# A change to a kernel

A Trainium2 kernel in Tile. Each change is traced through the code before it is run; then its result is given, and at the end why.

## The inputs

From the reference program:

~~~python
kernel_name = 'mk_prb_d1_jaxref_r4_b4dbb0'
~~~

The reference program's inputs, by name, type and shape:

~~~text
L0_attn_x: float32 [2, 1024, 512]
L0_attn_Wq: float32 [512, 512]
L0_attn_bq: float32 [512]
L0_attn_Wk: float32 [128, 512]
L0_attn_bk: float32 [128]
L0_attn_Wv: float32 [128, 512]
L0_attn_bv: float32 [128]
L0_attn_Wo: float32 [512, 512]
L0_attn_bo: float32 [512]
L0_attn_qn_w: float32 [32]
L0_attn_kn_w: float32 [32]
L0_attn_scale: float32 []
L0_ffn_W_gate: float32 [16, 512]
L0_ffn_W_qkv: float32 [1536, 512]
~~~

## The kernel

This version passes the check below. Parts that the changes do not touch are left out, as marked.

~~~python
import math
from contextlib import ExitStack
import concourse.bass as bass
import concourse.tile as tile
from concourse import mybir
from concourse._compat import with_exitstack
from concourse.masks import make_identity
F32 = mybir.dt.float32
F32R = mybir.dt.float32r
I32 = mybir.dt.int32
AF = mybir.ActivationFunctionType
ALU = mybir.AluOpType
AX = mybir.AxisListType
PSUM = bass.MemoryType.PSUM
DRAM = bass.MemoryType.DRAM
B, S, D = 2, 1024, 512
H, KV, HD = 16, 4, 32
NA = 784
WIN = 64
NBLK = B * S // 128
LN_EPS = 1e-5
RMS_EPS = 1e-8
MASK_FILL = -10000.0
INV_SQRT_HD = 1.0 / math.sqrt(HD)
SCORE_LIMIT = 60.0
VALUE_LIMIT = 1e6
ORDER = [1, 3, 0, 2]
class Fused:
    def __init__(self, ctx, tc, a):
        self.ctx, self.tc, self.nc, self.a = ctx, tc, tc.nc, a
    def constants(self):
        nc, tc, a = self.nc, self.tc, self.a
        k = self.k = self.ctx.enter_context(tc.tile_pool(name="keep", bufs=1))
        self.dr = self.ctx.enter_context(tc.tile_pool(name="dram", bufs=1, space=DRAM))
        self.ident = k.tile([128, 128], F32, name="ident")
        make_identity(nc, self.ident)
        self.ones = k.tile([128, 128], F32, name="ones")
        nc.gpsimd.memset(self.ones, 1.0)
        self.ecol = k.tile([128, 4, 8, 4], F32, name="ecol")
        nc.gpsimd.memset(self.ecol, 0.0)
        for c in range(4):
            nc.gpsimd.memset(self.ecol[:, c, :, c : c + 1], 1.0)
        self.sel = k.tile([128, 4, 128], F32R, name="sel")
        with tc.tile_pool(name="tmp", bufs=1) as tmp:
            selz = tmp.tile([128, 4, 128], F32, name="selz")
            nc.gpsimd.memset(selz, 0.0)
            nc.gpsimd.affine_select(
                selz.rearrange("p c (t j) -> p c t j", t=4),
                selz.rearrange("p c (t j) -> p c t j", t=4),
                pattern=[[-1, 4], [-32, 4], [0, 32]],
                compare_op=ALU.not_equal,
                fill=1.0,
                base=0,
                channel_multiplier=1,
            )
            nc.gpsimd.tensor_copy(self.sel, selz)
        self.hrev = k.tile([128, 16], F32, name="hrev")
        for h in range(H):
            nc.gpsimd.memset(self.hrev[:, h : h + 1], float(H - h))
        self.kf = k.tile([96, B * S], F32R, name="kf")
        self.kvf = k.tile([128, NBLK, 2, HD], F32, name="kvf")
        self.va = k.tile([128, NBLK, KV * HD], F32, name="va")
        self.vs = k.tile([128, NBLK, KV * HD], F32, name="vs")
        self.qs0 = k.tile([96, 4, 512], F32R, name="qs0")
        self.early, self.nstack = {}, 0
        self.bo = k.tile([128, D], F32, name="bo")
        self.flag = k.tile([1, 1], I32, name="flag")
        self.qa = [self.dr.tile([(H + KV) * HD, B * S], F32, name=f"qa_{s}") for s in "hl"]
        self.qf = [self.dr.tile([H * HD, B * S], F32, name=f"qf_{s}") for s in "hl"]
    def split(self, h, l, x, eng):
        self.nc.scalar.copy(h, x)
        eng.tensor_tensor(l, x, h.bitcast(F32), ALU.subtract)
    def newton_rsqrt(self, pool, out, v, shape, name):
        nc = self.nc
        t = pool.tile(shape, F32, name=f"{name}_t")
        y = pool.tile(shape, F32, name=f"{name}_y")
        nc.scalar.activation(t, v, AF.Ln)
        nc.scalar.activation(y, t, AF.Exp, scale=-0.5)
        nc.vector.scalar_tensor_tensor(t, v, -0.5, y, ALU.mult, ALU.mult)
        nc.vector.tensor_tensor(t, t, y, ALU.mult)
        nc.vector.scalar_tensor_tensor(out, t, 1.5, y, ALU.add, ALU.mult)
    def projections(self):
        nc, tc, a = self.nc, self.tc, self.a
        nc.scalar.preload_act_table_set("natural_log_exp_and_others")
        with ExitStack() as c:
            w = c.enter_context(tc.tile_pool(name="wts", bufs=1))
            self.p = c.enter_context(tc.tile_pool(name="work", bufs=2))
            self.ps = c.enter_context(tc.tile_pool(name="ps", bufs=3, space=PSUM))
            self.pt = c.enter_context(tc.tile_pool(name="pt", bufs=2, space=PSUM))
# ... lines 90 to 98 left out
            for g in range(4):
# ... lines 100 to 110 left out
                for t in range(4):
                    self.ffn_kv(g, t, (0,) if last else (0, 1))
                    self.norm_qk(g, t)
                if g == 0:
# ... lines 115 to 127 left out
                self.transposes_qk(g, 4)
            self.early[ORDER[0], 0] = self.ffn_stack(ORDER[0], 0)
            for t in range(4):
                self.ffn_kv(3, t, (1,))
    def weights(self, pool, stage, name, n, eng, tag="sel"):
        h = pool.tile([128, 4, n], F32R, bufs=1, name=f"{name}_h")
        l = pool.tile([128, 4, n], F32R, bufs=1, name=f"{name}_l")
        for kc in range(4):
            raw = stage.tile([128, n], F32, tag=tag, bufs=5 if tag == "pf" else 2, name=f"{name}_r{kc}")
            self.nc.sync.dma_start(raw, self.a[name][kc * 128 : (kc + 1) * 128, :])
            self.split(h[:, kc, :], l[:, kc, :], raw, eng)
        return h, l
    def small_tables(self, w):
        nc, a = self.nc, self.a
        self.ba = w.tile([128, 768], F32, name="ba")
        nc.scalar.dma_start(self.ba, a["ba"].partition_broadcast(128))
        nc.scalar.dma_start(self.bo, a["bo"].partition_broadcast(128))
        qk = w.tile([128, 65], F32, name="qkw")
        nc.scalar.dma_start(qk, a["qks"].partition_broadcast(128))
        cs = w.tile([128, 2, 8, HD], F32, name="cs")
        nc.scalar.dma_start(cs, a["cs"])
        wv = w.tile([128, 2, 2, HD], F32, name="wv")
        nc.gpsimd.tensor_copy(wv[:, 0, 0, :], qk[:, 0:32])
        nc.gpsimd.tensor_scalar(wv[:, 1, 0, :], qk[:, 32:64], qk[:, 64:65], None, ALU.mult)
        for i in range(2):
            for e in range(2):
                nc.gpsimd.tensor_copy(wv[:, i, 1, e::2], wv[:, i, 0, 1 - e :: 2])
        self.rt = w.tile([128, 2, 2, 8, HD], F32, name="rt")
        for i in range(2):
            for j in range(2):
                nc.gpsimd.tensor_tensor(
                    self.rt[:, i, j],
                    cs[:, j],
# ... lines 161 to 163 left out
        pr = w.tile([128, 2, HD], F32, name="prw")
        nc.vector.tensor_tensor(pr, wv[:, :, 0, :], wv[:, :, 0, :], ALU.mult)
        nc.vector.tensor_tensor(pr, pr[:, :, :], pr[:, :, :], ALU.max)
        pm = w.tile([128, 2, HD // 2], F32, name="pmw")
        nc.vector.tensor_tensor(pm, pr[:, :, 0::2], pr[:, :, 1::2], ALU.max)
        pp = w.tile([128, HD // 2], F32, name="ppw")
        nc.vector.tensor_tensor(pp, pm[:, 0, :], pm[:, 1, :], ALU.mult)
        self.bnd = w.tile([128, 8], F32, name="bnd")
# ... lines 172 to 175 left out
        self.kmax = w.tile([128, NBLK], F32, name="kmax")
    def load_x(self, g):
        nc, a = self.nc, self.a
        self.xg[g] = []
        for t in range(4 * g, 4 * g + 4):
            xg = self.p.tile([128, D], F32, tag="xg", bufs=4, name=f"xg{t}")
            nc.sync.dma_start(xg, a["x"][t * 128 : (t + 1) * 128, :])
            self.xg[g].append(xg)
    def ln(self, g, batches=((0, 1, 2, 3),)):
        nc, p = self.nc, self.p
        xg = self.xg[g]
        for ts in batches:
            n = len(ts)
            st = p.tile([128, 4, 6], F32, name="bst")
            mv = p.tile([128, 4, 2], F32, name="mv")
            var = p.tile([128, 4], F32, name="var")
            rs = p.tile([128, 4], F32, name="rs")
# ... lines 193 to 201 left out
    def transposes_x(self, g):
        nc = self.nc
        xh = self.p.tile([128, 4, 512], F32R, tag="xh", name=f"xh{g}")
        xl = self.p.tile([128, 4, 512], F32R, tag="xl", name=f"xl{g}")
        for t in range(4):
            ps = self.pt.tile([128, 4, 128], F32, tag="tr", name=f"xt{g}_{t}")
# ... lines 208 to 214 left out
        self.xt[g] = (xh, xl)
    def product(self, out, terms):
        n = len(terms)
        for i, (lhs, rhs) in enumerate(terms):
            self.nc.tensor.matmul(out, lhsT=lhs, rhs=rhs, start=i == 0, stop=i == n - 1)
    def token_terms(self, g, t, wts, lo, n):
        xh, xl = self.xt[g]
        wh, wl = wts
        sl = slice(t * 128, (t + 1) * 128)
        r = []
        for kc in range(4):
            r += [
                (xh[:, kc, sl], wh[:, kc, lo : lo + n]),
                (xh[:, kc, sl], wl[:, kc, lo : lo + n]),
                (xl[:, kc, sl], wh[:, kc, lo : lo + n]),
            ]
        return r
    def qkv(self, g, t):
        nc, p = self.nc, self.p
        if t == 0:
            self.gl = p.tile([128, 4, H], F32, tag="gl", name=f"gl{g}")
            self.ss = p.tile([128, 4, 20], F32, tag="ss", name=f"ss{g}")
            self.qk = {}
        ps = self.ps.tile([128, 1024], F32, tag="pj", name=f"qkv{g}_{t}")
        self.product(ps[:, 0:512], self.token_terms(g, t, self.wa, 0, 512))
        self.product(ps[:, 512:NA], self.token_terms(g, t, self.wa, 512, NA - 512))
        qk = p.tile([128, 20, HD], F32, tag="qk", bufs=4, name=f"qk{g}_{t}")
# ... lines 242 to 248 left out
        sq = p.tile([128, 20, HD], F32, tag="sq", bufs=1, name=f"sq{g}_{t}")
        nc.scalar.activation(sq, qk, AF.Square)
        nc.vector.tensor_reduce(self.ss[:, t, :], sq, AX.X, ALU.add)
    def shift_v(self, g):
        nc = self.nc
        b0 = 4 * g + (0 if g % 2 else 1)
        b1 = 4 * g + 4
        nc.scalar.dma_start(self.vs[0:64, b0:b1], self.va[64:128, b0 - 1 : b1 - 1])
        nc.scalar.dma_start(self.vs[64:128, b0:b1], self.va[0:64, b0:b1])
    def rope(self, g, t):
# ... lines 259 to 261 left out
        ta = p.tile([128, 20, HD], F32, tag="ta", bufs=1, name=f"ta{g}_{t}")
        tb = p.tile([128, 20, HD], F32, tag="tb", bufs=1, name=f"tb{g}_{t}")
        for i, lo, n in ((0, 0, H), (1, H, KV)):
            hs = slice(lo, lo + n)
            def tab(j, sl):
                v = self.rt[:, i, j, pos, sl]
                return v.unsqueeze(1).broadcast_to([128, n, v.shape[-1]])
# ... lines 269 to 274 left out
    def rms(self, g):
        nc, p = self.nc, self.p
        v = p.tile([128, 4, 20], F32, name="rmv")
        self.rr = p.tile([128, 4, 20], F32, tag="rr", name=f"rr{g}")
        nc.vector.tensor_scalar(v, self.ss, 1.0 / HD, RMS_EPS, ALU.mult, ALU.add)
        self.newton_rsqrt(p, self.rr, v, [128, 4, 20], "rm")
    def norm_qk(self, g, t):
        qk = self.qk[t]
        self.nc.vector.tensor_tensor(
            qk, qk, self.rr[:, t, :].unsqueeze(2).broadcast_to([128, 20, HD]), ALU.mult
        )
    def gate(self, g):
        nc, p = self.nc, self.p
        sh = [128, 4, H]
        def bc(v):
            return v.unsqueeze(2).broadcast_to(sh)
        m = p.tile([128, 4], F32, name="gm")
        s = p.tile([128, 4], F32, name="gs")
        e = p.tile(sh, F32, name="ge")
        q = p.tile(sh, F32, name="gq")
        self.oh = p.tile([128, 4, 2, H], F32, tag="oh", name=f"oh{g}")
# ... lines 296 to 307 left out
    def ffn_kv(self, g, t, parts=(0, 1)):
        nc, p = self.nc, self.p
        i0, n = parts[0], len(parts)
        ps = self.ps.tile([128, 1024], F32, tag="pj", name=f"fkv{g}_{t}_{i0}")
        for j, i in enumerate(parts):
            self.product(ps[:, j * 512 : (j + 1) * 512], self.token_terms(g, t, self.wkv, i * 512, 512))
        tmp = p.tile([128, 2, H, HD], F32, tag="sel", bufs=2, name=f"ftmp{g}_{t}_{i0}")
# ... lines 315 to 323 left out
    def k_stack(self, g):
        nc, p = self.nc, self.p
        ks = p.tile([128, 4, 3, HD], F32, tag="ks", bufs=1, name=f"ks{g}")
# ... lines 327 to 330 left out
        sq = p.tile([128, 4, HD], F32, name="ksq")
        nc.vector.tensor_tensor(sq, src, src, ALU.mult)
        nc.vector.tensor_reduce(self.kmax[:, 4 * g : 4 * g + 4], sq, AX.X, ALU.add)
        ps = self.pt.tile([128, 512], F32, tag="tr", name=f"kst{g}")
# ... lines 335 to 339 left out
    def ffn_q(self, g, hc):
# ... lines 341 to 343 left out
        ps = self.ps.tile([128, 2, 512], F32, tag="pj", name=f"fq{g}_{hc}")
# ... lines 345 to 355 left out
    def stage_out(self, ps, dst, hc, n, g):
        nc = self.nc
        for i in range(n):
            h = self.p.tile([128, 512], F32R, tag="soh", name=f"soh{g}_{hc}_{i}")
            l = self.p.tile([128, 512], F32R, tag="sol", name=f"sol{g}_{hc}_{i}")
            self.split(h, l, ps[:, i, :], nc.vector)
            r, t = slice((hc + i) * 128, (hc + i + 1) * 128), slice(g * 512, (g + 1) * 512)
            nc.sync.dma_start(dst[0][r, t], h.bitcast(F32))
            nc.sync.dma_start(dst[1][r, t], l.bitcast(F32))
    def transposes_qk(self, g, hc):
        nc = self.nc
        n = 2 if hc < 4 else 1
        ps = self.ps.tile([128, 2, 512], F32, tag="pj", name=f"tqk{g}_{hc}")
        for i in range(n):
            for t in range(4):
                nc.tensor.transpose(
                    ps[:, i, t * 128 : (t + 1) * 128],
                    self.qk[t].rearrange("p h d -> p (h d)")[:, (hc + i) * 128 : (hc + i + 1) * 128],
                    self.ident,
                )
        self.stage_out(ps[:, :n, :], self.qa, hc, n, g)
    def q_bound(self):
        nc, p = self.nc, self.p
        wh, wl = self.wq
        acc = p.tile([128, 4, H], F32, name="qb")
        for kc in range(4):
            t = p.tile([128, H, HD], F32, tag="sq", bufs=1, name=f"qbt{kc}")
# ... lines 383 to 386 left out
        ps = self.pt.tile([128, 512], F32, tag="tr", name="qbp")
        for kc in range(4):
# ... lines 389 to 393 left out
    def v_bound(self):
        nc, b = self.nc, self.bnd
        t = self.p.tile([128, 4], F32, name="vb")
        for i, (lo, src) in enumerate(((640, self.wa), (512, self.wkv))):
            w = src[0][:, :, lo : lo + (512 if i else 128)].bitcast(F32)
            nc.vector.tensor_reduce(t[:, 0:1], w, AX.XY, ALU.max)
            nc.vector.tensor_reduce(t[:, 1:2], w, AX.XY, ALU.min)
            nc.vector.tensor_scalar(t[:, 1:2], t[:, 1:2], -1.0, None, ALU.mult)
            nc.vector.tensor_tensor(t[:, 0:1], t[:, 0:1], t[:, 1:2], ALU.max)
            nc.vector.tensor_scalar(b[:, 3 + i : 4 + i], t[:, 0:1], D / VALUE_LIMIT, None, ALU.mult)
        bv = self.ba[:, 640:768]
        nc.vector.tensor_reduce(t[:, 0:1], bv, AX.X, ALU.max)
        nc.vector.tensor_reduce(t[:, 1:2], bv, AX.X, ALU.min)
        nc.vector.tensor_scalar(t[:, 1:2], t[:, 1:2], -1.0, None, ALU.mult)
        nc.vector.tensor_tensor(t[:, 0:1], t[:, 0:1], t[:, 1:2], ALU.max)
        nc.vector.scalar_tensor_tensor(b[:, 3:4], t[:, 0:1], 1.0 / VALUE_LIMIT, b[:, 3:4], ALU.mult, ALU.add)
    def decide(self):
        nc, p = self.nc, self.p
# ... lines 412 to 415 left out
        r = p.tile([128, 1], F32, name="bmax")
        nc.vector.tensor_reduce(r, b[:, 0:5], AX.X, ALU.max)
        ps = self.pt.tile([128, 512], F32, tag="tr", name="bmp")
        nc.tensor.transpose(ps[:1, :128], r, self.ident)
        m = p.tile([1, 1], F32, name="bmm")
        nc.vector.tensor_reduce(m, ps[:1, :128], AX.X, ALU.max)
        nc.vector.tensor_scalar(self.flag, m, 0.98, None, ALU.is_le)
    def fast(self):
        nc, tc, a = self.nc, self.tc, self.a
        with ExitStack() as c:
            self.f = c.enter_context(tc.tile_pool(name="f", reuse_waits="tile", bufs=2))
            self.fsc = c.enter_context(tc.tile_pool(name="fsc", reuse_waits="tile", bufs=3, space=PSUM))
            self.fnu = c.enter_context(tc.tile_pool(name="fnu", reuse_waits="tile", bufs=2, space=PSUM))
            self.fmi = c.enter_context(tc.tile_pool(name="fmi", reuse_waits="tile", bufs=1, space=PSUM))
            self.wo_h, self.wo_l = self.weights(self.f, self.f, "wo", D, nc.gpsimd, "pf")
            self.res, self.ys = {}, {}
            order = ORDER
            attn = [u for s in order for u in self.attn_units(s)]
            ffn = [u for s in order for u in self.ffn_units(s)]
            na, nf = len(attn), len(ffn)
            mix = []
            ia = 0
            for i, u in enumerate(ffn):
                mix.append(u)
                want = min(na, int((i + 1) * na / (0.8 * nf)))
                while ia < want:
                    mix.append(attn[ia])
                    ia += 1
            self.delayed = {}
            self.now = 0
            LAG = 2
            for i, u in enumerate(mix):
                self.now = i
                u[0]()
                for fn in self.delayed.pop(i, []):
                    fn()
                self.later(LAG, u[1])
            while self.delayed:
                self.now = min(self.delayed)
                for fn in self.delayed.pop(self.now):
                    fn()
    def later(self, n, fn):
        self.delayed.setdefault(self.now + n, []).append(fn)
    def load_stack(self, dst, src, rows, cols, order):
        for i, s in enumerate(order):
            self.nc.sync.dma_start(
                dst[i * 32 : (i + 1) * 32].bitcast(F32),
                src[s][rows, cols].rearrange("(h d) t -> d h t", d=HD),
            )
    def attn_units(self, s):
        return [self.attn_unit(s, *divmod(s, 2), c, u) for c in range(KV) for u in range(2)]
    def attn_unit(self, s, b, half, c, u):
        nc, f = self.nc, self.f
        box = {}
        head = half == 0 and u == 0
        def front():
            qs, ka = self.attn_stacks(s, c, u)
            pa = f.tile([128, 4, 4, 64], F32, tag="pa", bufs=3, name=f"pa{s}_{c}_{u}")
            for n in range(4):
                if n % 2 == 0:
                    sc = self.fsc.tile([128, 2, 256], F32, tag="sc", name=f"sa{s}_{c}_{u}_{n}")
                q0 = (4 * u + n) * 64
                k0 = max(0, q0 - (0 if half else 64))
                nc.tensor.matmul(
                    sc[:, n % 2, :].rearrange("p (h q) -> p h q", h=4),
                    lhsT=ka[:, 0, k0 : k0 + 128],
                    rhs=qs[:, :, n * 64 : n * 64 + 64],
                    start=True,
                    stop=True,
                )
                if n % 2:
                    nc.scalar.activation(
                        pa[:, n - 1 : n + 1].rearrange("p n h q -> p (n h q)"),
                        sc.rearrange("p n k -> p (n k)"),
                        AF.Exp,
                    )
            lo = 1 if head else 0
            m = pa[:, lo:].rearrange("p n h q -> p (n h) q")
            for sign, base in ((1, 64), (-1, 0)):
                nc.gpsimd.affine_select(
                    m, m, pattern=[[0, 16 - 4 * lo], [sign, 64]], compare_op=ALU.is_ge,
                    fill=0.0, base=base, channel_multiplier=-sign,
                )
            if head:
                nc.gpsimd.affine_select(
                    pa[:, 0], pa[:, 0], pattern=[[0, 4], [1, 64]], compare_op=ALU.is_ge,
                    fill=0.0, base=0, channel_multiplier=-1,
                )
            box["pa"] = pa
        def back():
            pa = box["pa"]
            if u == 0:
                self.numa = self.fnu.tile([128, 512], F32, tag="nu", name=f"na{s}_{c}")
                if c == 0:
                    self.dena = self.fmi.tile([128, 512], F32, tag="den", name=f"da{s}")
            for n in range(4):
                q0 = (4 * u + n) * 64
                blk = b * 8 + half * 4 + q0 // 128
                v = self.va if n % 2 or q0 + half == 0 else self.vs
                for t in range(4):
                    nc.tensor.matmul(
                        self.numa[32 * t : 32 * t + 32, q0 : q0 + 64],
                        lhsT=v[:, blk, c * 32 : c * 32 + 32],
                        rhs=pa[:, n, t, :],
                        start=True,
                        stop=True,
                        skip_group_check=True,
                    )
            for t in range(4):
                nc.tensor.matmul(
                    self.dena[32 * t : 32 * t + 32, u * 256 : u * 256 + 256].rearrange(
                        "p (n q) -> p n q", n=4
                    ),
                    lhsT=self.ecol[:, c].rearrange("p a b -> p (a b)"),
                    rhs=pa[:, :, t, :],
                    start=c == 0 and u == 0,
                    stop=c == KV - 1 and u == 1,
                    skip_group_check=True,
                )
            if u == 1:
                nt = f.tile([128, 512], F32, tag="nta", bufs=4, name=f"nta{s}_{c}")
                nc.scalar.copy(nt, self.numa)
                if c == 0:
                    self.nta = []
                self.nta.append(nt)
                if c == KV - 1:
                    self.attn_end(s, self.dena, self.nta)
        return front, back
    def attn_stacks(self, s, c, u):
        f = self.f
        qs = f.tile([96, 4, 256], F32R, tag="qsa", bufs=3, name=f"qsa{s}_{c}_{u}")
        q0 = s * 512 + u * 256
        self.load_stack(qs, self.qa, slice(c * 128, (c + 1) * 128), slice(q0, q0 + 256), (0, 0, 1))
        if u == 0:
            k0, k1 = s * 512 - (64 if s % 2 else 0), s * 512 + 512
            ka = f.tile([96, 1, 576], F32R, tag="ka", name=f"ka{s}_{c}")
            self.load_stack(
                ka[:, :, : k1 - k0], self.qa, slice((H + c) * HD, (H + c + 1) * HD), slice(k0, k1), (0, 1, 0)
            )
            self.ka = ka
        return qs, self.ka
    def ffn_stack(self, s, c):
        if (s, c) in self.early:
            return self.early.pop((s, c))
        self.nstack += 1
        if self.nstack % 2:
            qs = self.qs0
        else:
            qs = self.f.tile([96, 4, 512], F32R, tag="qsf", bufs=1, name=f"qsf{s}_{c}")
        self.load_stack(
            qs, self.qf, slice(c * 128, (c + 1) * 128), slice(s * 512, (s + 1) * 512), (0, 0, 1)
        )
        return qs
    def attn_end(self, s, den, nta):
        nc, f = self.nc, self.f
        rec = f.tile([128, 512], F32, tag="pf", bufs=5, name=f"rec{s}")
        rh = f.tile([128, 512], F32R, tag="rh", bufs=1, name=f"rh{s}")
        rl = f.tile([128, 512], F32R, tag="rl", bufs=1, name=f"rl{s}")
        nc.vector.reciprocal(rec, den)
        self.split(rh, rl, rec, nc.vector)
        ath = f.tile([128, 4, 512], F32R, tag="ath", bufs=1, name=f"ath{s}")
        atl = f.tile([128, 4, 512], F32R, tag="atl", bufs=1, name=f"atl{s}")
        def scale(c):
            bc = self.fmi.tile([128, 512], F32, tag="mi", bufs=2, name=f"bc{s}_{c}")
            nc.tensor.matmul(bc, lhsT=self.sel[:, c, :], rhs=rh, start=True, stop=False)
            nc.tensor.matmul(bc, lhsT=self.sel[:, c, :], rhs=rl, start=False, stop=True)
            nc.vector.tensor_tensor(nta[c], nta[c], bc, ALU.mult)
            self.split(ath[:, c, :], atl[:, c, :], nta[c], nc.vector)
        def oproj(t):
            po = self.fmi.tile([128, 512], F32, tag="mi", bufs=2, name=f"po{s}_{t}")
            sl = slice(t * 128, (t + 1) * 128)
            terms = []
            for c in range(4):
                terms += [
                    (ath[:, c, sl], self.wo_h[:, c, :]),
                    (ath[:, c, sl], self.wo_l[:, c, :]),
                    (atl[:, c, sl], self.wo_h[:, c, :]),
                ]
            self.product(po, terms)
            r = f.tile([128, D], F32, tag="res", bufs=6, name=f"res{s}_{t}")
            row = (s * 4 + t) * 128
            nc.sync.dma_start(r, self.a["x"][row : row + 128, :])
            nc.gpsimd.tensor_tensor(r, r, self.bo, ALU.add)
            nc.vector.tensor_tensor(r, r, po, ALU.add)
            self.res[s * 4 + t] = r
            self.finish(s * 4 + t)
        for c in range(4):
            self.later(1 + c, lambda c=c: scale(c))
        for t in range(4):
            self.later(8 + 2 * t, lambda t=t: oproj(t))
    def ffn_units(self, s):
        b, qc = divmod(s, 2)
        return [
            self.ffn_unit(s, b, qc, c, kb, kb == 0, kb == 4 * qc + 3)
            for c in range(4)
            for kb in range(4 * qc + 4)
        ]
    def ffn_unit(self, s, b, qc, c, kb, first, last):
        nc, f = self.nc, self.f
        blk = b * 8 + kb
        q0 = max(0, kb - 4 * qc) * 128
        n = 512 - q0
        box = {}
        def front():
            if first:
                self.qsf = self.ffn_stack(s, c)
                pf = f.tile([128, 4, 512], F32, tag="acc", bufs=5, name=f"acc{s}_{c}")
                pf = [pf[:, 0:2], pf[:, 2:4]]
            else:
                pf = [
                    f.tile([128, 2, 512], F32, tag="pf", bufs=5, name=f"pf{s}_{c}_{kb}_{i}") for i in range(2)
                ]
            qs = self.qsf
            for i in range(2):
                for j in range(2):
                    sc = self.fsc.tile([128, 512], F32, tag="sc", name=f"sf{s}_{c}_{kb}_{i}_{j}")
                    nc.tensor.matmul(
                        sc[:, 0:n],
                        lhsT=self.kf[:, blk * 128 : blk * 128 + 128],
                        rhs=qs[:, 2 * i + j, q0:512],
                        start=True,
                        stop=True,
                    )
                    nc.scalar.activation(pf[i][:, j, q0:512], sc[:, 0:n], AF.Exp, scale=INV_SQRT_HD)
                if kb >= 4 * qc:
                    nc.gpsimd.affine_select(
                        pf[i][:, :, q0 : q0 + 128], pf[i][:, :, q0 : q0 + 128],
                        pattern=[[0, 2], [1, 128]],
                        compare_op=ALU.is_ge, fill=0.0, base=0, channel_multiplier=-1,
                    )
            box["p"] = pf
        def back():
            pf = box["p"]
            if first:
                self.numf = self.fnu.tile([128, 512], F32, tag="nu", name=f"nf{s}_{c}")
                self.acc = pf
            else:
                for i in range(2):
                    nc.vector.tensor_tensor(
                        self.acc[i][:, :, q0:512], self.acc[i][:, :, q0:512], pf[i][:, :, q0:512], ALU.add
                    )
            for t in range(4):
                nc.tensor.matmul(
                    self.numf[32 * t : 32 * t + 32, q0:512],
                    lhsT=self.kvf[:, blk, 1, :],
                    rhs=pf[t // 2][:, t % 2, q0:512],
                    start=first,
                    stop=last,
                    skip_group_check=True,
                )
            if last:
                nt = f.tile([128, 512], F32, tag="ntf", bufs=4, name=f"ntf{s}_{c}")
                nc.scalar.copy(nt, self.numf)
                if c == 0:
                    self.ntf = []
                self.ntf.append((nt, self.acc))
                if c == 3:
                    self.ffn_end(s, self.ntf)
        return front, back
    def ffn_end(self, s, ntf):
        nc, f = self.nc, self.f
        box = {}
        def den():
            dn = self.fmi.tile([128, 512], F32, tag="mi", bufs=2, name=f"df{s}")
            for c in range(4):
                for t in range(4):
                    nc.tensor.matmul(
                        dn[32 * t : 32 * t + 32, :],
                        lhsT=self.ecol[:, c].rearrange("p a b -> p (a b)"),
                        rhs=ntf[c][1][t // 2][:, t % 2, :],
                        start=c == 0,
                        stop=c == 3,
                        skip_group_check=True,
                    )
            ds = f.tile([128, 512], F32, tag="pf", bufs=5, name=f"dnf{s}")
            nc.scalar.copy(ds, dn)
            box["ds"] = ds
        def rec():
            dt = self.fmi.tile([128, 4, 128], F32, tag="mi", bufs=2, name=f"dt{s}")
            for t in range(4):
                nc.tensor.transpose(dt[:, t, :], box["ds"][:, t * 128 : (t + 1) * 128], self.ident)
            r = f.tile([128, 4, 4, 4], F32, tag="rdf", name=f"rdf{s}")
            for t in range(4):
                nc.vector.reciprocal(
                    r[:, t], dt[:, t, :].rearrange("p (t j) -> p j t", j=32)[:, 0:4, :]
                )
            box["r"] = r
        def outp(t):
            yp = self.fmi.tile([128, 512], F32, tag="mi", bufs=2, name=f"yp{s}_{t}")
            for c in range(4):
                nc.tensor.transpose(
                    yp[:, c * 128 : (c + 1) * 128], ntf[c][0][:, t * 128 : (t + 1) * 128], self.ident
                )
            y = f.tile([128, H, HD], F32, tag="y", bufs=2, name=f"y{s}_{t}")
            nc.vector.tensor_tensor(
                y, yp.rearrange("p (h d) -> p h d", d=HD),
                box["r"][:, t].rearrange("p c t -> p (c t)").unsqueeze(2).broadcast_to([128, H, HD]),
                ALU.mult,
            )
            self.ys[s * 4 + t] = y
            self.finish(s * 4 + t)
        self.later(1, den)
        self.later(2, rec)
        for t in range(4):
            self.later(3 + t // 2, lambda t=t: outp(t))
    def finish(self, blk):
        if blk in self.ys and blk in self.res:
            nc = self.nc
            y, r = self.ys.pop(blk), self.res.pop(blk)
            yf = y.rearrange("p h d -> p (h d)")
            nc.vector.tensor_tensor(yf, yf, r, ALU.add)
            nc.sync.dma_start(self.a["out"][blk * 128 : (blk + 1) * 128, :], yf)
    def general(self):
        nc, tc, a = self.nc, self.tc, self.a
        N = B * S
        with ExitStack() as c:
            dr = c.enter_context(tc.tile_pool(name="gdram", bufs=1, space=DRAM))
            wp = c.enter_context(tc.tile_pool(name="gw", bufs=1))
            g = self.g = c.enter_context(tc.tile_pool(name="g", bufs=2))
            self.gps = c.enter_context(tc.tile_pool(name="gps", bufs=2, space=PSUM))
            self.gpo = c.enter_context(tc.tile_pool(name="gpo", bufs=2, space=PSUM))
            wo_h, wo_l = self.weights(wp, g, "wo", D, nc.vector)
            v_d = dr.tile([N, KV * HD], F32, name="v_d")
            nc.sync.dma_start(v_d.rearrange("(n p) d -> p n d", p=128), self.va)
            kv_d = dr.tile([N, 2, HD], F32, name="kv_d")
            nc.sync.dma_start(kv_d.rearrange("(n p) i d -> p n i d", p=128), self.kvf)
            kf_d = dr.tile([96, N], F32, name="kf_d")
            nc.sync.dma_start(kf_d, self.kf.bitcast(F32))
            o_d = [dr.tile([N, D], F32, name=f"o_d{i}") for i in range(2)]
            for kind in range(2):
                q_d = (self.qa, self.qf)[kind]
                with tc.For_i(0, B, 1) as b, tc.For_i(0, KV, 1) as cc:
                    qs = g.tile([96, 4, S], F32R, tag="gq", bufs=1, name=f"gq{kind}")
                    ks = g.tile([96, S], F32R, tag="gk", name=f"gk{kind}")
                    vs = g.tile([128, 8, HD], F32, tag="gv", name=f"gv{kind}")
                    cols = bass.ds(b * S, S)
                    self.load_stack(qs, q_d, bass.ds(cc * 128, 128), cols, (0, 0, 1))
                    if kind == 0:
                        for i, j in enumerate((0, 1, 0)):
                            nc.sync.dma_start(
                                ks[i * 32 : (i + 1) * 32].bitcast(F32),
                                self.qa[j][bass.ds(cc * HD + H * HD, HD), cols],
                            )
                        nc.sync.dma_start(
# ... lines 760 to 767 left out
                    for qb in range(8):
                        o = g.tile([128, 128], F32, tag="go", name=f"go{kind}_{qb}")
# ... lines 770 to 774 left out
            with tc.For_i(0, NBLK, 1) as n:
                rows = bass.ds(n * 128, 128)
                ao = g.tile([128, D], F32, tag="gao", name="gao")
                fo = g.tile([128, D], F32, tag="gfo", name="gfo")
                x = g.tile([128, D], F32, tag="gx", name="gx")
# ... lines 780 to 782 left out
                ps = self.gps.tile([128, 4, 128], F32, tag="gt", name="gat")
                for c4 in range(4):
                    nc.tensor.transpose(ps[:, c4, :], ao[:, c4 * 128 : (c4 + 1) * 128], self.ident)
                ah = g.tile([128, 4, 128], F32R, tag="gah", name="gah")
                al = g.tile([128, 4, 128], F32R, tag="gal", name="gal")
                self.split(ah, al, ps, nc.vector)
                po = self.gpo.tile([128, 512], F32, tag="gpo", name="gpo")
# ... lines 790 to 801 left out
    def general_head(self, kind, qb, t, qs, ks, vs, o):
        nc, g = self.nc, self.g
        sc = self.gps.tile([128, 2, 512], F32, tag="gsc", bufs=1, name=f"gsc{kind}_{qb}_{t}")
# ... lines 805 to 812 left out
        e = g.tile([128, S], F32, tag="ge", name=f"ge{kind}_{qb}_{t}")
# ... lines 814 to 825 left out
        m = g.tile([128, 1], F32, tag="gm", name=f"gm{kind}_{qb}_{t}")
# ... lines 827 to 831 left out
        et = g.tile([128, 8, 128], F32, tag="get", name=f"get{kind}_{qb}_{t}")
        for i in range(2):
            ps = self.gps.tile([128, 4, 128], F32, tag="gt", name=f"gt{kind}_{qb}_{t}_{i}")
# ... lines 835 to 838 left out
        pv = self.gpo.tile([128, 512], F32, tag="gpo", name=f"gpv{kind}_{qb}_{t}")
# ... lines 840 to 843 left out
def fused_kernel(ctx: ExitStack, tc: tile.TileContext, **a):
    m = Fused(ctx, tc, a)
    m.constants()
    m.projections()
    fits = tc.nc.values_load(m.flag[0:1, 0:1], min_val=0, max_val=1)
    with tc.If(fits == 1) as cmp:
        m.fast()
    with cmp.Else():
        m.general()
# ... lines 853 to 873 left out
def kernel(**inputs):
# ... lines 875 to 879 left out
    aps = {
        k: nc.dram_tensor(f"in_{k}", v.shape, mybir.dt.from_np(v.dtype), kind="ExternalInput").ap()
        for k, v in arrays.items()
    }
    aps["out"] = nc.dram_tensor("out_y", (B * S, D), F32, kind="ExternalOutput").ap()
# ... lines 885 to 889 left out
~~~

## The check

Each version is built for the chip and then run in the instruction-level simulator with its race detector on. The run must end, and the outputs must be finite and agree with the reference within bounds. A version can fail by a data race, a semaphore race, a deadlock, NaN or inf, wrong values, a read of memory that it has not written, or a refusal by the build. The simulator fills memory that was never written with NaN and refuses most reads of bytes that still belong to an earlier tile. Tile gives a tile its slot at its first write; tiles of one tag take their slots in the order in which the code first writes them, while other ready work may be reordered; a deadlock over slots is found when the kernel is built.

## Change 1, to the kernel above

~~~diff
--- before.py
+++ after.py
@@ -25,6 +25,8 @@
 SCORE_LIMIT = 60.0
 VALUE_LIMIT = 1e6
 ORDER = [1, 3, 0, 2]
+LAG = 2
+PF = 5
 class Fused:
     def __init__(self, ctx, tc, a):
         self.ctx, self.tc, self.nc, self.a = ctx, tc, tc.nc, a
@@ -133,7 +135,7 @@
         h = pool.tile([128, 4, n], F32R, bufs=1, name=f"{name}_h")
         l = pool.tile([128, 4, n], F32R, bufs=1, name=f"{name}_l")
         for kc in range(4):
-            raw = stage.tile([128, n], F32, tag=tag, bufs=5 if tag == "pf" else 2, name=f"{name}_r{kc}")
+            raw = stage.tile([128, n], F32, tag=tag, bufs=PF if tag == "pf" else 2, name=f"{name}_r{kc}")
             self.nc.sync.dma_start(raw, self.a[name][kc * 128 : (kc + 1) * 128, :])
             self.split(h[:, kc, :], l[:, kc, :], raw, eng)
         return h, l
@@ -424,71 +426,95 @@
         nc, tc, a = self.nc, self.tc, self.a
         with ExitStack() as c:
             self.f = c.enter_context(tc.tile_pool(name="f", reuse_waits="tile", bufs=2))
-            self.fsc = c.enter_context(tc.tile_pool(name="fsc", reuse_waits="tile", bufs=3, space=PSUM))
+            self.fsc = c.enter_context(tc.tile_pool(name="fsc", reuse_waits="tile", bufs=2, space=PSUM))
             self.fnu = c.enter_context(tc.tile_pool(name="fnu", reuse_waits="tile", bufs=2, space=PSUM))
             self.fmi = c.enter_context(tc.tile_pool(name="fmi", reuse_waits="tile", bufs=1, space=PSUM))
             self.wo_h, self.wo_l = self.weights(self.f, self.f, "wo", D, nc.gpsimd, "pf")
             self.res, self.ys = {}, {}
-            order = ORDER
-            attn = [u for s in order for u in self.attn_units(s)]
-            ffn = [u for s in order for u in self.ffn_units(s)]
-            na, nf = len(attn), len(ffn)
-            mix = []
-            ia = 0
-            for i, u in enumerate(ffn):
-                mix.append(u)
-                want = min(na, int((i + 1) * na / (0.8 * nf)))
-                while ia < want:
-                    mix.append(attn[ia])
-                    ia += 1
-            self.delayed = {}
-            self.now = 0
-            LAG = 2
-            for i, u in enumerate(mix):
-                self.now = i
-                u[0]()
-                for fn in self.delayed.pop(i, []):
-                    fn()
-                self.later(LAG, u[1])
-            while self.delayed:
-                self.now = min(self.delayed)
-                for fn in self.delayed.pop(self.now):
-                    fn()
-    def later(self, n, fn):
-        self.delayed.setdefault(self.now + n, []).append(fn)
+            with tc.manual_schedule(engines={mybir.EngineType.PE}):
+                self.interleave()
+    def interleave(self):
+        main = [u for s in ORDER for u in self.ffn_units(s)]
+        fill = []
+        for n, s in enumerate(ORDER):
+            at = self.attn_items(s)
+            mi = self.proj_items(ORDER[n - 1]) if n else []
+            k = 4
+            fill += at[:k]
+            while k < len(at) or mi:
+                fill += mi[:1] + at[k : k + 1]
+                mi, k = mi[1:], k + 1
+        tail = self.proj_items(ORDER[-1])
+        total = sum(c for c, _ in fill)
+        work = sum(u[0] for u in main)
+        due = {}
+        self.due = lambda n, fn: due.setdefault(self.now + n, []).append(fn)
+        done = spent = 0.0
+        self.open = False
+        for i in range(len(main) + LAG):
+            self.now = i
+            if i < len(main):
+                main[i][1]()
+            if i >= LAG:
+                main[i - LAG][3]()
+            if i < len(main):
+                main[i][2]()
+                done += main[i][0]
+            for fn in due.pop(i, []):
+                while self.open:
+                    cost, go = fill.pop(0)
+                    go()
+                    spent += cost
+                fn()
+            while fill and (spent + 0.5 * fill[0][0]) * work <= done * total:
+                cost, fn = fill.pop(0)
+                fn()
+                spent += cost
+        for _, fn in fill:
+            fn()
+        while due or tail:
+            self.now += 1
+            for fn in due.pop(self.now, []):
+                fn()
+            for _, fn in tail[:2]:
+                fn()
+            tail = tail[2:]
     def load_stack(self, dst, src, rows, cols, order):
         for i, s in enumerate(order):
             self.nc.sync.dma_start(
                 dst[i * 32 : (i + 1) * 32].bitcast(F32),
                 src[s][rows, cols].rearrange("(h d) t -> d h t", d=HD),
             )
-    def attn_units(self, s):
-        return [self.attn_unit(s, *divmod(s, 2), c, u) for c in range(KV) for u in range(2)]
+    def attn_items(self, s):
+        units = [self.attn_unit(s, *divmod(s, 2), c, u) for c in range(KV) for u in range(2)]
+        items = []
+        for i in range(len(units) + 1):
+            if i < len(units):
+                items.append((430, units[i][0]))
+            if i:
+                items.append((1160, units[i - 1][1]))
+        return items
     def attn_unit(self, s, b, half, c, u):
         nc, f = self.nc, self.f
         box = {}
         head = half == 0 and u == 0
         def front():
             qs, ka = self.attn_stacks(s, c, u)
-            pa = f.tile([128, 4, 4, 64], F32, tag="pa", bufs=3, name=f"pa{s}_{c}_{u}")
+            sc = self.fsc.tile([128, 4, 256], F32, tag="sc", name=f"sa{s}_{c}_{u}")
             for n in range(4):
-                if n % 2 == 0:
-                    sc = self.fsc.tile([128, 2, 256], F32, tag="sc", name=f"sa{s}_{c}_{u}_{n}")
                 q0 = (4 * u + n) * 64
                 k0 = max(0, q0 - (0 if half else 64))
                 nc.tensor.matmul(
-                    sc[:, n % 2, :].rearrange("p (h q) -> p h q", h=4),
+                    sc[:, n, :].rearrange("p (h q) -> p h q", h=4),
                     lhsT=ka[:, 0, k0 : k0 + 128],
                     rhs=qs[:, :, n * 64 : n * 64 + 64],
                     start=True,
                     stop=True,
                 )
-                if n % 2:
-                    nc.scalar.activation(
-                        pa[:, n - 1 : n + 1].rearrange("p n h q -> p (n h q)"),
-                        sc.rearrange("p n k -> p (n k)"),
-                        AF.Exp,
-                    )
+            pa = f.tile([128, 4, 4, 64], F32, tag="pa", bufs=3, name=f"pa{s}_{c}_{u}")
+            nc.scalar.activation(
+                pa.rearrange("p n h q -> p (n h q)"), sc.rearrange("p n k -> p (n k)"), AF.Exp
+            )
             lo = 1 if head else 0
             m = pa[:, lo:].rearrange("p n h q -> p (n h) q")
             for sign, base in ((1, 64), (-1, 0)):
@@ -568,41 +594,48 @@
         return qs
     def attn_end(self, s, den, nta):
         nc, f = self.nc, self.f
-        rec = f.tile([128, 512], F32, tag="pf", bufs=5, name=f"rec{s}")
+        rec = f.tile([128, 512], F32, tag="pf", bufs=PF, name=f"rec{s}")
         rh = f.tile([128, 512], F32R, tag="rh", bufs=1, name=f"rh{s}")
         rl = f.tile([128, 512], F32R, tag="rl", bufs=1, name=f"rl{s}")
         nc.vector.reciprocal(rec, den)
         self.split(rh, rl, rec, nc.vector)
-        ath = f.tile([128, 4, 512], F32R, tag="ath", bufs=1, name=f"ath{s}")
-        atl = f.tile([128, 4, 512], F32R, tag="atl", bufs=1, name=f"atl{s}")
+        self.norm = nta, rh, rl
+    def proj_items(self, s):
+        nc, f = self.nc, self.f
+        box = {}
         def scale(c):
-            bc = self.fmi.tile([128, 512], F32, tag="mi", bufs=2, name=f"bc{s}_{c}")
+            nta, rh, rl = self.norm
+            if c == 0:
+                box["h"] = f.tile([128, 4, 512], F32R, tag="ath", bufs=1, name=f"ath{s}")
+                box["l"] = f.tile([128, 4, 512], F32R, tag="atl", bufs=1, name=f"atl{s}")
+            bc = self.fmi.tile([128, 512], F32, tag="mi", name=f"bc{s}_{c}")
             nc.tensor.matmul(bc, lhsT=self.sel[:, c, :], rhs=rh, start=True, stop=False)
             nc.tensor.matmul(bc, lhsT=self.sel[:, c, :], rhs=rl, start=False, stop=True)
             nc.vector.tensor_tensor(nta[c], nta[c], bc, ALU.mult)
-            self.split(ath[:, c, :], atl[:, c, :], nta[c], nc.vector)
-        def oproj(t):
-            po = self.fmi.tile([128, 512], F32, tag="mi", bufs=2, name=f"po{s}_{t}")
+            self.split(box["h"][:, c, :], box["l"][:, c, :], nta[c], nc.gpsimd)
+        def oproj(t, part):
+            if part == 0:
+                box["po"] = self.fmi.tile([128, 512], F32, tag="mi", name=f"po{s}_{t}")
+            po = box["po"]
             sl = slice(t * 128, (t + 1) * 128)
-            terms = []
-            for c in range(4):
-                terms += [
-                    (ath[:, c, sl], self.wo_h[:, c, :]),
-                    (ath[:, c, sl], self.wo_l[:, c, :]),
-                    (atl[:, c, sl], self.wo_h[:, c, :]),
-                ]
-            self.product(po, terms)
-            r = f.tile([128, D], F32, tag="res", bufs=6, name=f"res{s}_{t}")
+            for c in (2 * part, 2 * part + 1):
+                h, l = box["h"][:, c, sl], box["l"][:, c, sl]
+                for i, (x, w) in enumerate(((h, self.wo_h), (h, self.wo_l), (l, self.wo_h))):
+                    nc.tensor.matmul(
+                        po, lhsT=x, rhs=w[:, c, :], start=c == 0 and i == 0, stop=c == 3 and i == 2
+                    )
+            self.open = part == 0
+            if part == 0:
+                return
+            r = f.tile([128, D], F32, tag="res", bufs=5, name=f"res{s}_{t}")
             row = (s * 4 + t) * 128
             nc.sync.dma_start(r, self.a["x"][row : row + 128, :])
             nc.gpsimd.tensor_tensor(r, r, self.bo, ALU.add)
             nc.vector.tensor_tensor(r, r, po, ALU.add)
             self.res[s * 4 + t] = r
             self.finish(s * 4 + t)
-        for c in range(4):
-            self.later(1 + c, lambda c=c: scale(c))
-        for t in range(4):
-            self.later(8 + 2 * t, lambda t=t: oproj(t))
+        items = [(430, lambda c=c: scale(c)) for c in range(4)]
+        return items + [(1280, lambda t=t, p=p: oproj(t, p)) for t in range(4) for p in range(2)]
     def ffn_units(self, s):
         b, qc = divmod(s, 2)
         return [
@@ -616,34 +649,41 @@
         q0 = max(0, kb - 4 * qc) * 128
         n = 512 - q0
         box = {}
-        def front():
+        def front(i):
+            if i == 0:
+                begin()
+            score(i)
+        def begin():
             if first:
                 self.qsf = self.ffn_stack(s, c)
                 pf = f.tile([128, 4, 512], F32, tag="acc", bufs=5, name=f"acc{s}_{c}")
                 pf = [pf[:, 0:2], pf[:, 2:4]]
             else:
-                pf = [
-                    f.tile([128, 2, 512], F32, tag="pf", bufs=5, name=f"pf{s}_{c}_{kb}_{i}") for i in range(2)
-                ]
-            qs = self.qsf
-            for i in range(2):
+                pf = [None, None]
+            box["p"], box["q"] = pf, self.qsf
+        def score(i):
+            pf, qs = box["p"], box["q"]
+            if pf[i] is None:
+                pf[i] = f.tile([128, 2, 512], F32, tag="pf", bufs=PF, name=f"pf{s}_{c}_{kb}_{i}")
+            if True:
+                sc = self.fsc.tile([128, 2, 512], F32, tag="sc", name=f"sf{s}_{c}_{kb}_{i}")
                 for j in range(2):
-                    sc = self.fsc.tile([128, 512], F32, tag="sc", name=f"sf{s}_{c}_{kb}_{i}_{j}")
                     nc.tensor.matmul(
-                        sc[:, 0:n],
+                        sc[:, j, 0:n],
                         lhsT=self.kf[:, blk * 128 : blk * 128 + 128],
                         rhs=qs[:, 2 * i + j, q0:512],
                         start=True,
                         stop=True,
                     )
-                    nc.scalar.activation(pf[i][:, j, q0:512], sc[:, 0:n], AF.Exp, scale=INV_SQRT_HD)
+                nc.scalar.activation(
+                    pf[i][:, :, q0:512], sc[:, :, 0:n], AF.Exp, scale=INV_SQRT_HD
+                )
                 if kb >= 4 * qc:
                     nc.gpsimd.affine_select(
                         pf[i][:, :, q0 : q0 + 128], pf[i][:, :, q0 : q0 + 128],
                         pattern=[[0, 2], [1, 128]],
                         compare_op=ALU.is_ge, fill=0.0, base=0, channel_multiplier=-1,
                     )
-            box["p"] = pf
         def back():
             pf = box["p"]
             if first:
@@ -664,19 +704,19 @@
                     skip_group_check=True,
                 )
             if last:
-                nt = f.tile([128, 512], F32, tag="ntf", bufs=4, name=f"ntf{s}_{c}")
+                nt = f.tile([128, 512], F32, tag="ntf", bufs=5, name=f"ntf{s}_{c}")
                 nc.scalar.copy(nt, self.numf)
                 if c == 0:
                     self.ntf = []
                 self.ntf.append((nt, self.acc))
                 if c == 3:
                     self.ffn_end(s, self.ntf)
-        return front, back
+        return 4 * 2 * 1.75 * n / 4 + 100, lambda: front(0), lambda: front(1), back
     def ffn_end(self, s, ntf):
         nc, f = self.nc, self.f
         box = {}
         def den():
-            dn = self.fmi.tile([128, 512], F32, tag="mi", bufs=2, name=f"df{s}")
+            dn = self.fmi.tile([128, 512], F32, tag="mi", name=f"df{s}")
             for c in range(4):
                 for t in range(4):
                     nc.tensor.matmul(
@@ -687,11 +727,11 @@
                         stop=c == 3,
                         skip_group_check=True,
                     )
-            ds = f.tile([128, 512], F32, tag="pf", bufs=5, name=f"dnf{s}")
+            ds = f.tile([128, 512], F32, tag="pf", bufs=PF, name=f"dnf{s}")
             nc.scalar.copy(ds, dn)
             box["ds"] = ds
         def rec():
-            dt = self.fmi.tile([128, 4, 128], F32, tag="mi", bufs=2, name=f"dt{s}")
+            dt = self.fmi.tile([128, 4, 128], F32, tag="mi", name=f"dt{s}")
             for t in range(4):
                 nc.tensor.transpose(dt[:, t, :], box["ds"][:, t * 128 : (t + 1) * 128], self.ident)
             r = f.tile([128, 4, 4, 4], F32, tag="rdf", name=f"rdf{s}")
@@ -701,7 +741,7 @@
                 )
             box["r"] = r
         def outp(t):
-            yp = self.fmi.tile([128, 512], F32, tag="mi", bufs=2, name=f"yp{s}_{t}")
+            yp = self.fmi.tile([128, 512], F32, tag="mi", name=f"yp{s}_{t}")
             for c in range(4):
                 nc.tensor.transpose(
                     yp[:, c * 128 : (c + 1) * 128], ntf[c][0][:, t * 128 : (t + 1) * 128], self.ident
@@ -714,16 +754,16 @@
             )
             self.ys[s * 4 + t] = y
             self.finish(s * 4 + t)
-        self.later(1, den)
-        self.later(2, rec)
+        self.due(1, den)
+        self.due(2, rec)
         for t in range(4):
-            self.later(3 + t // 2, lambda t=t: outp(t))
+            self.due(3 + t, lambda t=t: outp(t))
     def finish(self, blk):
         if blk in self.ys and blk in self.res:
             nc = self.nc
             y, r = self.ys.pop(blk), self.res.pop(blk)
             yf = y.rearrange("p h d -> p (h d)")
-            nc.vector.tensor_tensor(yf, yf, r, ALU.add)
+            nc.gpsimd.tensor_tensor(yf, yf, r, ALU.add)
             nc.sync.dma_start(self.a["out"][blk * 128 : (blk + 1) * 128, :], yf)
     def general(self):
         nc, tc, a = self.nc, self.tc, self.a
~~~

### Trace

1. Hunks in order.
 - Constants `LAG = 2`, `PF = 5` replace the local lag and the literal 5.
 - `fsc` goes from 3 to 2 buffers. `fast` now enters `tc.manual_schedule(engines={mybir.EngineType.PE})` around `interleave`, with fill items, a `due` table and an `open` flag.
 - `attn_units` becomes `attn_items`; the `sc` tile becomes `[128, 4, 256]`, and one Exp covers it.
 - `attn_end` stores `self.norm`; `proj_items` holds `scale` and a two-part `oproj`. "mi" drops from 2 buffers to 1, `res` from 6 to 5, and the `ath`/`atl` split moves to gpsimd.
 - `ffn_unit` fronts are cut in two, with `sc` `[128, 2, 512]`. `ntf` goes from 4 to 5. `ffn_end` uses `self.due`, with `outp` at 3 + t. `finish` adds on gpsimd.

2. Space. PSUM before: sc 3, nu 2, mi 2, den 1 = 8 banks. After: sc is 1024 fp32 = 4 KiB = 2 banks, times 2 = 4; nu 2, mi 1, den 1, again 8. In SBUF, `res` loses 2048 bytes per partition and `ntf` gains 2048, so the sum is unchanged.

3. Operand legality. In `sc[:, n, :]`, n = 0,1 lie in the first bank and 2,3 in the second; `sc[:, j, 0:n]` is one bank per j. Each matmul stays in one bank, as the Trainium skill's PSUM page requires. Do the new gpsimd operations touch PSUM, which that page forbids? `box["l"]`, `nta[c]`, `box["h"]`, `yf` and `r` are all SBUF tiles. Legal.

4. Order inside `fill`. `attn_items` gives 16 items: f0 f1 b0 f2 b1 f3 b2 f4 b3 f5 b4 f6 b5 f7 b6 b7. For s=3, `at[:4]` goes first, then each of the 12 projection items of s=1 precedes one of at[4..15]. Does `self.norm` get overwritten early? `attn_end(3)` is in b7 = at[15], after mi[11], so every `scale` reads its own norm. Does `nta` (4 slots) block? b1 = at[4] writes the new c=0 tile after mi[0] = `scale(0)`; b3, b5, b7 come after their scales too. `rh`, `rl` are rewritten only at b7. `ath` is rewritten by the next group's scale, after all earlier `oproj`.

5. One "mi" bank and an open accumulation. `oproj(t,0)` leaves `po` half summed while PE order is fixed. The item between the parts is an attention item, using sc, nu and den only. Ffn fronts and backs also avoid mi. Could `den`, `rec` or `outp` ask for mi while it is open? `while self.open: ... fill.pop(0)` runs part 1 first; part 1 is always two items later. In the tail, `tail[:2]` takes (part 0, part 1) together. Closed. The start flag is set only at c=0, i=0, so part 1 adds onto the same bank.

6. Pacing. A unit costs 3.5n+100. A qc=1 column is 12448, a qc=0 column 4880; work = 138624. Fill is 4·12720 + 3·11960 = 86760, ratio 0.626. Steps: s=1 holds units 0–31, s=3 32–63, s=0 64–79, s=2 80–95.
 `attn_end(1)` starts at spent 11560, needing done about 19397: step 11. `attn_end(3)` needs about 58827: step 36. `attn_end(0)`: step 62. `attn_end(2)`: step 94.

7. Tag "pf", 5 slots. At step i: front0(i), back(i-2), front1(i), due, fill. At front0 the live tiles are 2+2+1 = 5; after back(i-2) and front1, 4. `rec` or `ds` makes 5. Do both meet? `ds` is written at steps 34, 66, 82 and 98, and read by the transposes one step later; `rec` is at 11, 36, 62 and 94. At step 34 `self.open` is true: o3p0 ran in step 33 (32520+640 is below 33532). The forced pops are b6 and o3p1, and b7 stays for step 36. No meeting.
 After `ds`, does front0(35) want a sixth slot? Its Exp waits, but the PE needs only an sc slot for its scores, then runs back(33), which frees two pf tiles before front1 needs another sc. No cycle.

8. Tag "acc", 5 slots. Four of s=1 are held until `den` at 34; s=3 c=0 takes the fifth at 32 and c=1 comes at 40. For s=0: c=0 at 64, `den(3)` at 66, c=1 at 68. For s=2: 80, 82, 84. Free in time.

9. Tag "ntf", 5 slots. `outp(3)` runs at 68–71; nt(0,0) is written at step 69 as the fifth, nt(0,1) at 73. `outp(0)` runs at 84–87; nt(2,0) at 85, nt(2,1) at 89. Free in time.

10. `res` (5) and `y` (2). res(1,·) is complete by step 34 and consumed by y at 36–39; res(3,0) starts after that, about step 45. res(3,·) is done by step 62 and consumed at 68–71; res(0,0) follows near step 76. For block s=0, res(0,1) comes near step 82, y(0,0) and y(0,1) at 84, 85; y(0,2) and y(0,3) at 86, 87 take freed slots and wait for res(0,2) near 88 and res(0,3) near 93. The next y is at 100. No blockage.

11. Tags "nu", "den", "pa", "sc". One `numf` and one `numa` are live at once, each ended by its copy before the next of its kind starts. `dena` of the next group begins at b0, after the previous reciprocal, whose `rec` slot step 7 shows available. `pa`: f0 f1 b0 f2 b1 holds at most two or three tiles. `sc` is released by its Exp, whose `pa` or `pf` slot depends on earlier PE work only, apart from the case closed in step 7.

12. Names and first reads. `box["p"]` gets both halves in score(0) and score(1) before back two steps later. `self.qsf` keeps the stack across fill work. The next stack load follows front1 of the previous unit. The first unit of each column has q0 = 0, so `acc` is fully written. `dena` at u=1 finds bits cleared by the bank-wide first start at u=0 and overwrites, in the same order as before.

13. End of loop. The last back is at i = 97; `ffn_end` schedules `den` at 98. Remaining fill is flushed, then `now` becomes 98: `den`, scales; 99: `rec`, scales; 100–103: `outp(t)`, both `oproj` parts. Every block meets its `res`.

14. Left-out lines (projections, ffn_q, general and others) share no altered name in the printed text except `weights`, where tag "sel" keeps 2. This trace leaves open how `manual_schedule` behaves. The riskiest access is the single mi bank with split `oproj`; `while self.open` closes it. With slot counts also closing under fixed PE order, the forecast is a pass.

Verdict before the run: it passes the check (chance of passing: 82 in 100).

### Result

The version passed the check.

## Why change 1 passed

A near version deadlocked:

~~~text
DeadlockException: Deadlock detected!
Tile qsf0_3_5161 (needed by I-5162, InstDMACopy from kernel.py::484) is waiting for a slot of tag 'qsf' of pool 'f' (bufs=1); all of that tag's slots are held by qsf0_1_4853.
Tile ntf0_0_4923 (needed by I-4924, InstTensorCopy from kernel.py::708) is waiting for a slot of tag 'ntf' of pool 'f' (bufs=4); all of that tag's slots are held by ntf3_0_3963, ntf3_1_4233, ntf3_2_4471, ntf3_3_4733.
Tile qsa2_3_1_5589 (needed by I-5590, InstDMACopy from kernel.py::484) is waiting for a slot of tag 'qsa' of pool 'f' (bufs=3); all of that tag's slots are held by qsa2_2_0_5059, qsa2_2_1_5212, qsa2_3_0_5402.
[cut]
~~~

From that version to this one:

~~~diff
--- before.py
+++ after.py
@@ -628,5 +628,5 @@
             if part == 0:
                 return
-            r = f.tile([128, D], F32, tag="res", bufs=6, name=f"res{s}_{t}")
+            r = f.tile([128, D], F32, tag="res", bufs=5, name=f"res{s}_{t}")
             row = (s * 4 + t) * 128
             nc.sync.dma_start(r, self.a["x"][row : row + 128, :])
@@ -705,5 +705,5 @@
                 )
             if last:
-                nt = f.tile([128, 512], F32, tag="ntf", bufs=4, name=f"ntf{s}_{c}")
+                nt = f.tile([128, 512], F32, tag="ntf", bufs=5, name=f"ntf{s}_{c}")
                 nc.scalar.copy(nt, self.numf)
                 if c == 0:
~~~

The most fragile place is the tag of the ffn numerators. `ffn_end(3)` runs in the back of unit 63, at step 65, so `self.due(3 + t, lambda t=t: outp(t))` spreads the transposes over steps 68 to 71. Each `outp` reads all four `ntf[c][0]`, so no slot frees before `outp(3)` at 71. The back of unit 67 writes nt for s=0, c=0 at step 69. `bufs=5` gives it a fifth slot.

With `bufs=4`, `ntf0_0_4923` waits on `ntf3_0` to `ntf3_3`, as the message says. Its "nu" bank then stays held. At step 70, by the pacing, the back of unit 68 takes the other bank, and the attention back for s=2, c=1, u=0 needs a third. PE, held in code order, likely stops there, before `outp(3)`. `qsa2_2_0`, whose scores come next in the fill, is still held, which fits; the message does not name "nu".

The rule comes from code and message: a slot frees after its last reader, and that reader stood behind the waiter.

The original kernel lived with four: `3 + t // 2` put the last `outp` four steps after `ffn_end`, queued ahead of the next column's last back, which writes its `nt`, and PE order was not manual.

Tile found the deadlock while building, so nothing reaches a chip.

The trace in hindsight. Step 9 decided it, and its numbers recount: `outp(3)` at 68–71, the fifth tile at 69, the next at 73. It did not spell out the jam that four slots cause through "nu".
False, without effect on the outcome:
- Step 6, "about 58827": it computes to about 58830; step 36 stands.
- Step 10, "about step 45": the pacing gives 48.
- Step 10, "wait for res(0,2) near 88": the first half runs at 84, so the due `outp` at 85 forces the second half then; only res(0,3) waits, to 93.

Step 14 left `manual_schedule` open; the build now shows this order is free of slot deadlock. The pass also settles the split `oproj` in the simulator. On the chip: not run.

To carry over. When a change fixes PE order and spreads a group's last readers over more steps, find the step at which the next group first writes the same tag, and count slots until the last reader. Then check whether the stalled writer holds a PSUM bank that PE needs before it reaches that reader.
